# A change to a kernel

A Trainium2 kernel in raw Bass. Each change is traced through the code before it is run; then its result is given, and at the end why.

## The inputs

From the reference program:

~~~python
kernel_name = 'mk_xattn_ffn_d2_seqx_r8_f9e1e2'
~~~

The reference program's inputs, by name, type and shape:

~~~text
x: float32 [8, 128, 256]
ctx_2048: float32 [8, 128, 256]
L0_xattn_theta_w: float32 [64, 128]
L0_xattn_theta_b: float32 [64]
L0_xattn_phi_w: float32 [64, 128]
L0_xattn_phi_b: float32 [64]
L0_xattn_g_w: float32 [64, 128]
L0_xattn_g_b: float32 [64]
L0_xattn_ln_gamma: float32 [64, 256]
L0_xattn_ln_beta: float32 [64, 256]
L0_xattn_out_w: float32 [128, 64]
L0_xattn_out_b: float32 [128]
L0_ffn_w_gate: float32 [1024, 256]
L0_ffn_w_up: float32 [1024, 256]
L0_ffn_w_down: float32 [256, 1024]
L1_xattn_Wq: float32 [256, 256]
L1_xattn_bq: float32 [256]
L1_xattn_Wkv: float32 [256, 512]
L1_xattn_bkv: float32 [512]
L1_xattn_Wp: float32 [256, 256]
L1_xattn_bp: float32 [256]
L1_ffn_w1: float32 [1024, 256]
L1_ffn_b1: float32 [1024]
L1_ffn_gamma: float32 [1024]
L1_ffn_beta: float32 [1024]
L1_ffn_w2: float32 [256, 1024]
L1_ffn_b2: float32 [256]
~~~

## The kernel

This version passes the check below. Parts that the changes do not touch are left out, as marked.

~~~python
from contextlib import ExitStack
import numpy as np
import concourse.bass as bass
from concourse import mybir
ALU = mybir.AluOpType
ACT = mybir.ActivationFunctionType
AX = mybir.AxisListType
F32 = mybir.dt.float32
BF16 = mybir.dt.bfloat16
I16 = mybir.dt.int16
P = 128
T = 8
NP = T // 2
D = 256
F = 1024
FC = F // P
L = 64
H = 16
HD = D // H
NK = T * P
SLOT = 64
EPS = 1e-5
QMIN = 1e-8
LN255 = float(np.log(255.0))
TINY = 2.0 ** -100
U = T * H
RND_LAG = 2
MOVE_LAG = 3
DVE_MOVE_LAG = 4
TR_LAG = 5
AV_LAG = 7
O_LAG = 6
N_STAT_AT, N_APPLY_AT, N_TR_AT, Q_PROJ_AT, Q_TR_AT = 3, 4, 5, 6, 7
FIRST = 3
SCORES_AT = 10
PROJ_LAG = 9
TOKEN_BANKS = (0, 1, 6, 7)
MOVE_EVERY = 4
PAIR_BANK = (0, 2, 6, 0)
THPH_BANK = (0, 2, 6, 4)
G_BANK = (1, 3, 7, 5)
K_BANK = (4, 3, 4, 3)
K_TR_BANK = (5, 5, 7, 5, 7, 5, 7, 5)
GATE_BANKS = (4, 5, 0, 1)
UP_BANKS = (6, 7, 2, 3)
ROWS = ["bq", "bk", "bp", "b2"]
WIDE_ROWS = ["b1", "gamma", "beta"]
def projected_at(u):
    t, r = divmod(u - PROJ_LAG, H)
    return t - 1 if r == 0 and 1 <= t < T else None
def by_dve(u):
    return u % MOVE_EVERY == 0
def moved_by_dve(u):
    return u // MOVE_EVERY + 1
def build(nc, x, ctx_in, att_w, out_w, gam_bet, cols, ident, hada, blk, rows, wide_rows, w_gate, w_up, w_down,
          wq, wkv, wp, w1, w2, out):
    with ExitStack() as stack:
        def sb(name, shape, dt=F32):
            return stack.enter_context(nc.sbuf_tensor(name, shape, dt))
        def sem(name):
            return stack.enter_context(nc.semaphore(name))
        xs = sb("xs", [P, T, D])
        cx = sb("cx", [P, T, D])
        xc = sb("xc", [P, T, D])
        x1 = sb("x1", [P, T, D])
        xn = sb("xn", [P, T, D])
        x2, x3 = xc, xs
        attw = sb("attw", [P, 3 * L])
        outw = sb("outw", [P, P])
        gb = sb("gb", [P, 2, D])
        col = sb("col", [P, 6])
        idf = sb("idf", [P, P])
        idb = sb("idb", [P, P], BF16)
        h128 = sb("h128", [P, P])
        half_mean = sb("half_mean", [P, P])
        ones = sb("ones", [P, P])
        mhalf = sb("mhalf", [P, T])
        row = sb("row", [P, len(ROWS) * D])
        rowv = {n: row[:, D * i:D * i + D] for i, n in enumerate(ROWS)}
        wqs = sb("wqs", [P, 2, D])
        wkvs = sb("wkvs", [P, 2, 2 * D])
        wps = sb("wps", [P, 2, D])
        stage = sb("stage", [P, 2, 2 * F])
        tern = sb("tern", [P, 5, 2 * F], BF16)
        wint = sb("wint", [P, 2 * F], I16)
        wsum = sb("wsum", [P, 5])
        wmean = sb("wmean", [P, 5])
        wrec = sb("wrec", [P, 5])
        st = sb("st", [P, T, 2, 6])
        mv = sb("mv", [P, 4, T, 2])
        ve = sb("ve", [P, 4, T])
        rstd = sb("rstd", [P, 4, T])
        small = sb("small", [P, 24, T])
        am, amr, sd, fac, ymx, ycl, yrc, yqs, ydq, nmr = (small[:, i, :] for i in range(10))
        fsum, fneg, fsq, fvar, frs, fnrs = (small[:, i, :] for i in range(10, 16))
        ra = sb("ra", [P, 9 * 1024])
        prob = ra[:, 4096:6144].rearrange("p (b n) -> p b n", b=2)
        probT = ra[:, 6144:8192].rearrange("p (b n) -> p b n", b=2)
        kT = ra[:, 0:4096].bitcast(BF16).rearrange("p (j n) -> p j n", j=H // 2)
        qT = ra[:, 4096:8192].bitcast(BF16).rearrange("p (t j n) -> p t j n", t=T, j=H // 2)
        vq = ra[:, 8192:9216].bitcast(BF16).rearrange("p (t n) -> p t n", t=T)
        rb = sb("rb", [P, 12 * 1024])
        ctxT = rb[:, 0:2048].rearrange("p (c n) -> p c n", c=2)
        vT = rb[:, 2048:4096].rearrange("p (c n) -> p c n", c=2)
# ... lines 105 to 117 left out
        rq = [rb[:, b:b + 512].bitcast(BF16) for b in (9728, 10240, 7680)]
        rT = [rb[:, 10752 + 512 * b:11264 + 512 * b].bitcast(BF16) for b in range(3)]
        q4 = [rb[:, 4096 + 1024 * b:5120 + 1024 * b].bitcast(BF16) for b in range(2)]
        qz = [rb[:, 1024 * b:1024 * b + 1024].bitcast(BF16).rearrange("p (j e n) -> p j e n", e=2, n=P) for b in range(2)]
# ... lines 122 to 143 left out
        prc = sb("prc", [P, NP, 4])
        mvt = sb("mvt", [P, NP, 2])
        mst = sb("mst", [P, NP, 4])
        ka = sb("ka", [P, 2 * H])
        ks = sb("ks", [P, 2 * H])
        kr = sb("kr", [P, 2 * H])
        sq = sb("sq", [P, T, H])
        va = sb("va", [P, 3, 2])
        nm = sb("nm", [P, 3])
        eb = sb("eb", [P, 3])
        es = sb("es", [P, 2, H])
        er = sb("er", [P, H])
        ps = stack.enter_context(nc.psum_tensor("ps", [P, 8 * 512], F32))
        def bank(b, n=1):
            return ps[:, b * 512:(b + n) * 512]
        def bank16(b):
            return bank(b).bitcast(BF16)
        ld_x = [sem(f"ld_x{j}") for j in range(NP)]
        ld_c = [sem(f"ld_c{j}") for j in range(NP)]
        ld_att, ld_const, ld_row, ld_kvw, ld_qpw = (sem(n) for n in
                                                    ("ld_att", "ld_const", "ld_row", "ld_kvw", "ld_qpw"))
        ld_wide, ld_ident = sem("ld_wide"), sem("ld_ident")
        ld_w = [sem(f"ld_w{i}") for i in range(5)]
        out_done = sem("out_done")
        const_set = sem("const_set")
        idb_set = sem("idb_set")
        xc_set = sem("xc_set")
        dve_link = sem("dve_link")
        pool_link = sem("pool_link")
        ln_stats, ln_rstd, ln_out = sem("ln_stats"), sem("ln_rstd"), sem("ln_out")
        w_abs, w_tot, w_scale, w_int, w_tern = (sem(n) for n in ("w_abs", "w_tot", "w_scale", "w_int", "w_tern"))
        a_thph, a_g, a_thph_sb, a_g_sb = sem("a_thph"), sem("a_g"), sem("a_thph_sb"), sem("a_g_sb")
        a_sc, a_max, a_exp, a_norm, a_pT, a_pT_act, a_pT_dve = (
            sem(n) for n in ("a_sc", "a_max", "a_exp", "a_norm", "a_pT", "a_pT_act", "a_pT_dve"))
        a_tx, a_tx_sb, a_mom, a_avg, a_var, a_rstd, a_h, a_w, a_x1 = (
            sem(n) for n in ("a_tx", "a_tx_sb", "a_mom", "a_avg", "a_var", "a_rstd", "a_h", "a_w", "a_x1"))
        c_t, c_t_sb, k_ps, k_hat, k_hi, k_three, k_tr, k_tr_sb = (
            sem(n) for n in ("c_t", "c_t_sb", "k_ps", "k_hat", "k_hi", "k_three", "k_tr", "k_tr_sb"))
        k_zero = sem("k_zero")
        v_ps, v_sb, v_q, v_tr, v_tr_sb = (sem(n) for n in ("v_ps", "v_sb", "v_q", "v_tr", "v_tr_sb"))
        xq_done, xq_tr, xq_tr_sb = sem("xq_done"), sem("xq_tr"), sem("xq_tr_sb")
        d_diag, sb_ps, sb_done = sem("d_diag"), sem("sb_ps"), sem("sb_done")
        gu_ps, g_scaled, g_silu, gu_out, mix_sum, mix_dif = (
            sem(n) for n in ("gu_ps", "g_scaled", "g_silu", "gu_out", "mix_sum", "mix_dif"))
        y_ps, y_scale, y_int, y_bf, y_tr, y_tr_sb, dn_ps, x2_done = (
            sem(n) for n in ("y_ps", "y_scale", "y_int", "y_bf", "y_tr", "y_tr_sb", "dn_ps", "x2_done"))
        q_pad = [sem(f"q_pad{b}") for b in range(2)]
        qz_zero = sem("qz_zero")
        n_tr, n_tr_sb, q_ps, q_four, q_tr, q_tr_sb = (
            sem(n) for n in ("n_tr", "n_tr_sb", "q_ps", "q_four", "q_tr", "q_tr_sb"))
        q_quant = sem("q_quant")
        s_ps, s_max, s_bias, s_exp, s_round, s_tr, s_tr_dve, s_tr_act, s_av = (
            sem(n) for n in ("s_ps", "s_max", "s_bias", "s_exp", "s_round", "s_tr", "s_tr_dve", "s_tr_act", "s_av"))
        o_norm, o_tr, o_tr_sb, p_ps, x3_done, x2b = (
            sem(n) for n in ("o_norm", "o_tr", "o_tr_sb", "p_ps", "x3_done", "x2b"))
        f_ps, f_h, f_gelu, f_mean, f_sq, f_rstd, f_norm, f_gamma, f_scale, f_int, f_bf, f_tr, f_tr_sb, f_dn, f_out, x3b = (
            sem(n) for n in ("f_ps", "f_h", "f_gelu", "f_mean", "f_sq", "f_rstd", "f_norm", "f_gamma", "f_scale",
                             "f_int", "f_bf", "f_tr", "f_tr_sb", "f_dn", "f_out", "x3b"))
        wp_set = sem("wp_set")
        x_d = x.rearrange("b p d -> p b d")
        c_d = ctx_in.rearrange("b p d -> p b d")
        o_d = out.rearrange("b p d -> p b d")
        w_d = [w_gate, w_up, w_down, w1, w2]
        GATE, UP, DOWN, W1, W2 = range(5)
        def tokens(n):
            return xqb[:, n % 2, :] if n < NP else xq4[:, n - NP, :]
        def mixing(hf, level):
            src = (inter[:, hf, :, :], mixed, inter[:, hf, :, :])[level]
            dst = (mixed, inter[:, hf, :, :], mixes[hf])[level]
            split = dict(b=2, c=FC >> (level + 1))
            return tuple(v.rearrange("p (a b c) n -> p a b (c n)", **split) for v in (src, dst))
        def wslot(i):
            return stage[:, i % 2, :]
        def pair(buf, j):
            return buf[:, 2 * j:2 * j + 2, :]
        block = stack.enter_context(nc.Block())
        @block.sync
        def _(sp):
            sp.dma_start(attw[:, :], att_w).then_inc(ld_att, 16)
            for j in range(NP):
                sp.dma_start(pair(xs, j), pair(x_d, j)).then_inc(ld_x[j], 16)
                sp.dma_start(pair(cx, j), pair(c_d, j)).then_inc(ld_c[j], 16)
            sp.dma_start(wkvs[:, :, :], wkv).then_inc(ld_kvw, 16)
            for i in range(2):
                sp.dma_start(wslot(i), w_d[i]).then_inc(ld_w[i], 16)
            sp.dma_start(wqs[:, :, :], wq).then_inc(ld_qpw, 16)
            sp.dma_start(wps[:, :, :], wp).then_inc(ld_qpw, 16)
            for i in range(2, 5):
                sp.wait_ge(w_int, i - 1)
                sp.dma_start(wslot(i), w_d[i]).then_inc(ld_w[i], 16)
            sp.wait_ge(qz_zero, 1)
            for t in range(T):
                if t == T // 2:
                    sp.wait_ge(q_four, NP)
                    sp.dma_start(wide, wide_rows.to_broadcast([P, wide.shape[1]])).then_inc(ld_wide, 16)
                sp.wait_ge(q_tr_sb, t + 1)
                if t >= 2:
                    sp.wait_ge(s_ps, H * (t - 1))
                for e in range(2):
                    r = slice(SLOT * e, SLOT * e + SLOT)
                    sp.dma_start(qz[t % 2][r, :, e, :], qT[r, t, :, :]).then_inc(q_pad[t % 2], 16)
            for t in range(T):
                sp.wait_ge(f_out, t + 1)
                sp.dma_start(o_d[:, t, :], xn[:, t, :]).then_inc(out_done, 16)
            sp.wait_ge(out_done, 16 * T)
        @block.gpsimd
        def _(pool):
            link_n = [0]
            def link(ins):
                link_n[0] += 1
                ins.then_inc(pool_link, 1)
                pool.wait_ge(pool_link, link_n[0])
            def rsqrt(src, tmp, dst, n, done):
                link(nc.gpsimd.tensor_scalar(tmp, src, EPS, 1.0, ALU.add, ALU.mult))
                nc.gpsimd.tensor_tensor(dst, tmp, mhalf[:, 0:n], ALU.pow).then_inc(done, 1)
            def ln(stage_i, j):
                pool.wait_ge(ln_stats, NP * stage_i + j + 1)
                rsqrt(mv[:, stage_i, 2 * j:2 * j + 2, 1], ve[:, stage_i, 2 * j:2 * j + 2],
                      rstd[:, stage_i, 2 * j:2 * j + 2], 2, ln_rstd)
# ... lines 263 to 272 left out
            def latent_rstd(j):
                pool.wait_ge(a_var, j + 1)
                rsqrt(mst[:, j, 1:2], mst[:, j, 2:3], mst[:, j, 3:4], 1, a_rstd)
            def k_parts(j):
                v = k3[j % 2].rearrange("p (a s d) -> p a s d", s=4, d=HD)
                pool.wait_ge(k_hi, j + 1)
                h3 = kh.rearrange("p (a d) -> p a d", d=HD)
                r3 = kr1.rearrange("p (a d) -> p a d", d=HD)
                link(nc.gpsimd.tensor_tensor(r3, h3, v[:, :, 0, :], ALU.subtract))
                link(nc.gpsimd.tensor_copy(v[:, :, 1, :], r3))
                nc.gpsimd.tensor_tensor(v[:, :, 2, :], r3, v[:, :, 1, :], ALU.subtract).then_inc(k_three, 1)
# ... lines 284 to 309 left out
            def x2_bp(j):
                pool.wait_ge(x2_done, 2 * j + 2)
                pool.wait_ge(ld_row, 16)
                nc.gpsimd.tensor_tensor(pair(x1, j), pair(x2, j),
                                        rowv["bp"].unsqueeze(1).to_broadcast([P, 2, D]), ALU.add).then_inc(x2b, 1)
            for j in range(NP):
                ln(2, j)
                if j < NP - 1:
                    x2_bp(j)
            def x3_b2(t):
                pool.wait_ge(x3_done, t + 1)
                nc.gpsimd.tensor_tensor(x1[:, t, :], x3[:, t, :], rowv["b2"], ALU.add).then_inc(x3b, 1)
            for u in range(U):
# ... lines 323 to 326 left out
                if u == H:
                    x2_bp(NP - 1)
                if projected_at(u - 3) is not None:
                    x3_b2(projected_at(u - 3))
                tl = projected_at(u - 2)
                if tl is not None and tl % 2 == 1:
                    ln(3, tl // 2)
            def f_minus_mean(t):
                pool.wait_ge(f_gelu, t + 1)
                nc.gpsimd.tensor_scalar(fneg[:, t:t + 1], fsum[:, t:t + 1], -1.0 / F, None, ALU.mult).then_inc(f_mean, 1)
            def f_gammas(t):
                pool.wait_ge(f_norm, t + 1)
                pool.wait_ge(ld_wide, 16)
                nc.gpsimd.tensor_tensor(hw[t], hw[t], rowv["gamma"], ALU.mult).then_inc(f_gamma, 1)
            def f_rstds(t):
                pool.wait_ge(f_sq, t + 1)
                c = slice(t, t + 1)
                link(nc.gpsimd.tensor_scalar(fvar[:, c], fsq[:, c], 1.0 / F, EPS, ALU.mult, ALU.add))
                link(nc.gpsimd.tensor_tensor(frs[:, c], fvar[:, c], mhalf[:, 0:1], ALU.pow))
                nc.gpsimd.tensor_tensor(fnrs[:, c], frs[:, c], fneg[:, c], ALU.mult).then_inc(f_rstd, 1)
# ... lines 347 to 357 left out
        def _(act):
            A = nc.scalar.activation
# ... lines 360 to 365 left out
            act.wait_ge(ld_ident, 16)
            nc.scalar.activation(idb[:, :], idf[:, :], ACT.Copy).then_inc(idb_set, 1)
            def thph_out(j):
                act.wait_ge(a_thph, j + 1)
                act.wait_ge(ld_const, 80)
                b = bank(THPH_BANK[j])
                A(thph[:, j, 0:D], b[:, 0:D], ACT.Identity, bias=col[:, 0:1])
                A(thph[:, j, D:2 * D], b[:, D:2 * D], ACT.Identity, bias=col[:, 1:2]).then_inc(a_thph_sb, 1)
            def exps(j):
                act.wait_ge(a_max, j + 1)
                if j >= 2:
                    act.wait_ge(a_pT, j - 1)
                for i in range(4):
                    ins = A(prob[:, j % 2, D * i:D * i + D], bank(PAIR_BANK[j], 2)[:, D * i:D * i + D], ACT.Exp,
                            bias=nmax[:, j, i:i + 1], accum_out=psm[:, j, i:i + 1])
                ins.then_inc(a_exp, 1)
            def pT_out(j):
                act.wait_ge(a_pT, j + 1)
                if j >= 2:
                    act.wait_ge(a_tx, j - 1)
                A(probT[:, j % 2, 0:512], bank(PAIR_BANK[j]), ACT.Copy).then_inc(a_pT_act, 1)
            def tx_out(j):
                act.wait_ge(a_tx, j + 1)
                A(tx[:, j, :], bank(PAIR_BANK[j])[:, 0:D], ACT.Identity,
                  bias=col[:, 2:3]).then_inc(a_tx_sb, 1)
            def w_sums(i):
                act.wait_ge(ld_w[i], 16)
                A(tern[:, i, :], wslot(i), ACT.Abs, accum_out=wsum[:, i:i + 1]).then_inc(w_abs, 1)
            def w_round(i):
                act.wait_ge(w_scale, i + 1)
                if i >= 1:
                    act.wait_ge(w_tern, i)
                A(wint[:, :], wslot(i), ACT.Identity, scale=wrec[:, i:i + 1]).then_inc(w_int, 1)
            def ctxT_out(j):
                act.wait_ge(c_t, j + 1)
                A(ctxT[:, :, D * j:D * j + D], bank(4 + j % 2).rearrange("p (c n) -> p c n", c=2),
                  ACT.Copy).then_inc(c_t_sb, 1)
            def k_high(j):
                act.wait_ge(k_hat, j + 1)
                if j >= 2:
                    act.wait_ge(k_tr, 2 * (j - 1))
                act.wait_ge(k_zero, 2)
                v = k3[j % 2].rearrange("p (a s d) -> p a s d", s=4, d=HD)
                A(v[:, :, 0, :], kh.rearrange("p (a d) -> p a d", d=HD), ACT.Copy).then_inc(k_hi, 1)
            def kT_out(t):
                act.wait_ge(k_tr, t + 1)
                A(kT[:, :, P * t:P * t + P], bank16(K_TR_BANK[t]).rearrange("p (j n) -> p j n", j=H // 2),
                  ACT.Copy).then_inc(k_tr_sb, 1)
            def vT_out(c):
                act.wait_ge(v_ps, c + 1)
                A(vT[:, c, :], bank(4, 2), ACT.Identity, bias=col[:, 4 + c:5 + c]).then_inc(v_sb, 1)
# ... lines 417 to 441 left out
            kT_out(1)
            k_high(1)
            pT_out(3)
            w_round(1)
            tx_out(3)
            kT_out(2)
            kT_out(3)
            k_high(2)
            w_sums(2)
            kT_out(4)
            kT_out(5)
            k_high(3)
            w_sums(3)
            w_round(2)
            def sB_out(j):
                act.wait_ge(sb_ps, j + 1)
                A(sB[:, D * j:D * j + D], bank(j % 2)[:, 0:D], ACT.Identity,
                  scale=wmean[:, GATE:GATE + 1]).then_inc(sb_done, 1)
            def silu(n):
                act.wait_ge(g_scaled, n + 1)
                if n >= 2:
                    act.wait_ge(gu_out, n - 1)
                A(sl[:, n % 2, :], gs[:, n % 2, :], ACT.Silu).then_inc(g_silu, 1)
            def y_round(t):
                act.wait_ge(y_scale, t + 1)
                if t >= 2:
                    act.wait_ge(y_bf, t - 1)
                A(yi[:, t % 2, :], bank(2 * (t % 2), 2), ACT.Identity, scale=yqs[:, t:t + 1]).then_inc(y_int, 1)
            sB_out(0)
            kT_out(6)
            kT_out(7)
            sB_out(1)
            w_sums(4)
            sB_out(2)
            sB_out(3)
            for n in range(2 * FC):
                silu(n)
                if n in (3, 7):
                    w_round(3 if n == 3 else 4)
            def n_out(j):
                act.wait_ge(n_tr, j + 1)
                A(xn3T[:, :, D * j:D * j + D], bank(6).rearrange("p (c n) -> p c n", c=2),
                  ACT.Copy).then_inc(n_tr_sb, 1)
            def qT_out(t):
                act.wait_ge(q_tr, t + 1)
                A(qT[:, t, :, :], bank16(6).rearrange("p (j n) -> p j n", j=H // 2),
                  ACT.Copy).then_inc(q_tr_sb, 1)
            def o_out(t):
                act.wait_ge(o_tr, t + 1)
                if t >= 2:
                    act.wait_ge(p_ps, t - 1)
                A(oT[:, t % 2, :, :], bank(7 if t == T - 1 else 6)[:, 0:D].rearrange("p (c n) -> p c n", c=2),
                  ACT.Copy).then_inc(o_tr_sb, 1)
            def attention(u):
                if u < U:
                    t, h = divmod(u, H)
                    act.wait_ge(s_bias, u + 1)
                    if u >= 3:
                        act.wait_ge(s_round, u - 2)
                    if h == 0 and t >= 2:
                        act.wait_ge(o_norm, t - 1)
                    A(esc[u % 3], bank(2 * (u % 3), 2), ACT.Exp, bias=eb[:, u % 3:u % 3 + 1], scale=sq[:, t, h:h + 1],
                      accum_out=es[:, t % 2, h:h + 1]).then_inc(s_exp, 1)
                w = u - MOVE_LAG
                if 0 <= w < U and not by_dve(w):
                    act.wait_ge(s_tr, w + 1)
                    if w >= 3:
                        act.wait_ge(s_av, w - 2)
                    A(rT[w % 3].bitcast(F32), bank(6), ACT.Copy).then_inc(s_tr_act, 1)
                tp = projected_at(w + TR_LAG)
                if tp is not None:
                    o_out(tp)
            for t in range(T + 7):
                if t < T:
                    y_round(t)
                j = (t - N_TR_AT) // 2
                if (t - N_TR_AT) % 2 == 0 and 0 <= j < NP:
                    n_out(j)
                if t >= Q_TR_AT:
                    qT_out(t - Q_TR_AT)
                if 0 < t - SCORES_AT <= FIRST:
                    attention(t - SCORES_AT - 1)
            for u in range(FIRST, U + MOVE_LAG):
                attention(u)
            def gelu(t):
                act.wait_ge(f_h, t + 1)
                A(hw[t], hw[t], ACT.Gelu, accum_out=fsum[:, t:t + 1]).then_inc(f_gelu, 1)
            def f_squares(t):
                act.wait_ge(f_mean, t + 1)
                if t >= 1:
                    act.wait_ge(f_sq, t)
                A(squares, hw[t], ACT.Square, bias=fneg[:, t:t + 1], accum_out=fsq[:, t:t + 1]).then_inc(f_sq, 1)
            def f_normalise(t):
                act.wait_ge(f_rstd, t + 1)
                A(hw[t], hw[t], ACT.Identity, bias=fnrs[:, t:t + 1], scale=frs[:, t:t + 1]).then_inc(f_norm, 1)
            def f_round(t):
                act.wait_ge(f_scale, t + 1)
                if t >= 2:
                    act.wait_ge(f_bf, t - 1)
                A(yi[:, t % 2, :], hw[t], ACT.Identity, scale=yrc[:, t:t + 1]).then_inc(f_int, 1)
            for t in range(T + 3):
                if t < T:
                    gelu(t)
                if t == 0:
                    o_out(T - 1)
                if t >= 3:
                    f_round(t - 3)
                if 1 <= t <= T:
                    f_normalise(t - 1)
                if t < T:
                    f_squares(t)
        @block.vector
        def _(dve):
            V = nc.vector
            link_n = [0]
            def link(ins):
                link_n[0] += 1
                ins.then_inc(dve_link, 1)
                dve.wait_ge(dve_link, link_n[0])
            def ln_statistics(stage_i, j, src):
                for t in (2 * j, 2 * j + 1):
                    ins = V.bn_stats(st[:, t, 0, :], src[:, t, :])
                link(ins)
                for t in (2 * j, 2 * j + 1):
                    ins = V.bn_aggr(mv[:, stage_i, t, :], st[:, t, 0, :])
                ins.then_inc(ln_stats, 1)
            def ln_apply(stage_i, j, src):
                dve.wait_ge(ln_rstd, NP * stage_i + j + 1)
                for t in (2 * j, 2 * j + 1):
                    ins = V.tensor_scalar(xn[:, t, :], src[:, t, :], mv[:, stage_i, t, 0:1],
                                          rstd[:, stage_i, t:t + 1], ALU.subtract, ALU.mult)
                ins.then_inc(ln_out, 1)
            def a_g_out(j):
                dve.wait_ge(a_g, j + 1)
                V.tensor_copy(gsb[:, j, :], bank(G_BANK[j])[:, 0:D]).then_inc(a_g_sb, 1)
            def a_maximum(j):
                dve.wait_ge(a_sc, j + 1)
                V.tensor_reduce(nmax[:, j, :], bank(PAIR_BANK[j], 2).rearrange("p (i n) -> p i n", i=4), AX.X,
                                ALU.max, negate=True).then_inc(a_max, 1)
            def a_normalise(j):
                dve.wait_ge(a_exp, j + 1)
                link(V.reciprocal(prc[:, j, :], psm[:, j, :]))
                for i in range(4):
                    pr = prob[:, j % 2, D * i:D * i + D]
                    ins = V.tensor_scalar(pr, pr, prc[:, j, i:i + 1], None, ALU.mult)
                ins.then_inc(a_norm, 1)
            def a_pT_out(j):
                dve.wait_ge(a_pT, j + 1)
                if j >= 2:
                    dve.wait_ge(a_tx, j - 1)
                V.tensor_copy(probT[:, j % 2, 512:1024], bank(PAIR_BANK[j] + 1)).then_inc(a_pT_dve, 1)
            def a_moments(j):
                dve.wait_ge(a_tx_sb, j + 1)
                link(V.bn_stats(st[:, j, 1, :], tx[:, j, :]))
                link(V.bn_aggr(mvt[:, j, :], st[:, j, 1, :]))
                m = mvt[:, j, 0:1]
                V.scalar_tensor_tensor(out=mvt[:, j, 1:2], in0=m, scalar=m, in1=mvt[:, j, 1:2],
                                       op0=ALU.mult, op1=ALU.add).then_inc(a_mom, 1)
            def a_variance(j):
                dve.wait_ge(a_avg, j + 1)
                s = mst[:, j, :]
                link(V.tensor_copy(s[:, 0:2], bank(PAIR_BANK[j] + 1)[:, 0:2]))
                link(V.tensor_tensor(s[:, 2:3], s[:, 0:1], s[:, 0:1], ALU.mult))
                V.tensor_tensor(s[:, 1:2], s[:, 1:2], s[:, 2:3], ALU.subtract).then_inc(a_var, 1)
            def a_affine(j):
                dve.wait_ge(a_rstd, j + 1)
                dve.wait_ge(ld_const, 80)
                s = mst[:, j, :]
                link(V.scalar_tensor_tensor(out=hh[:, j, :], in0=tx[:, j, :], scalar=s[:, 0:1],
                                            in1=gb[:, 0, :], op0=ALU.subtract, op1=ALU.mult))
                link(V.scalar_tensor_tensor(out=tx[:, j, :], in0=hh[:, j, :], scalar=s[:, 3:4],
                                            in1=gb[:, 1, :], op0=ALU.mult, op1=ALU.add))
                V.tensor_scalar(hh[:, j, :], tx[:, j, :], 0.0, None, ALU.max).then_inc(a_h, 1)
            def a_residual(j):
                dve.wait_ge(a_w, j + 1)
                dve.wait_ge(xc_set, j + 1)
                V.scalar_tensor_tensor(out=pair(x1, j), in0=bank(PAIR_BANK[j], 2).rearrange("p (b n) -> p b n", b=2)[:, :, 0:D],
                                       scalar=col[:, 3:4], in1=pair(xc, j), op0=ALU.add,
                                       op1=ALU.add).then_inc(a_x1, 1)
            def quantise_rows(psum, bias, j, factor, scale, out_i):
# ... lines 622 to 625 left out
                link(V.tensor_scalar(scale, ka[:, :], factor / 127.0, QMIN, ALU.mult, ALU.max))
                link(V.reciprocal(kr[:, :], scale))
                if factor != 1.0:
                    link(V.tensor_scalar(kr[:, :], kr[:, :], factor, None, ALU.mult))
                return V.tensor_tensor(out_i.rearrange("p (a d) -> p a d", d=HD), kb3,
                                       kr[:, :].unsqueeze(2).to_broadcast([P, 2 * H, HD]), ALU.mult)
            def k_quant(j):
# ... lines 633 to 640 left out
            def v_quant(c):
                dve.wait_ge(v_sb, c + 1)
                link(V.tensor_reduce(va[:, 0, c:c + 1], vT[:, c, :], AX.X, ALU.max, apply_absolute_value=True))
                link(V.tensor_scalar(va[:, 1, c:c + 1], va[:, 0, c:c + 1], 1.0 / 127.0, QMIN, ALU.mult, ALU.max))
                link(V.reciprocal(va[:, 2, c:c + 1], va[:, 1, c:c + 1]))
                link(V.tensor_scalar(vi[:, c, :], vT[:, c, :], va[:, 2, c:c + 1], None, ALU.mult))
                V.tensor_scalar(vb[:, c, :], vi[:, c, :], 127.0, -127.0, ALU.min, ALU.max).then_inc(v_q, 1)
            def v_out(c):
                dve.wait_ge(v_tr, c + 1)
                V.tensor_copy(vq[:, :, P * c:P * c + P],
                              bank16(5).rearrange("p (t n) -> p t n", t=T)).then_inc(v_tr_sb, 1)
            def w_scales(i):
                dve.wait_ge(w_tot, i + 1)
                link(V.tensor_scalar(wmean[:, i:i + 1], bank(2)[:, i:i + 1], 1.0 / (D * F), EPS, ALU.mult, ALU.max))
                V.reciprocal(wrec[:, i:i + 1], wmean[:, i:i + 1]).then_inc(w_scale, 1)
            def w_clip(i):
                dve.wait_ge(w_int, i + 1)
                V.tensor_scalar(tern[:, i, :], wint[:, :], 1.0, -1.0, ALU.min, ALU.max).then_inc(w_tern, 1)
            def quantise_tokens(j, levels, n):
# ... lines 660 to 662 left out
                link(V.tensor_scalar(am[:, tj], am[:, tj], EPS, None, ALU.max))
                link(V.reciprocal(amr[:, tj], am[:, tj]))
                if 2 <= n < NP:
                    dve.wait_ge(xq_tr, n - 1)
# ... lines 667 to 674 left out
            def xqT_out(j, n, b):
                dve.wait_ge(xq_tr, n + 1)
                V.tensor_copy(xqT[:, :, D * j:D * j + D], b.rearrange("p (c n) -> p c n", c=2)).then_inc(xq_tr_sb, 1)
# ... lines 678 to 687 left out
            def x1_statistics(j):
                dve.wait_ge(a_x1, j + 1)
                ln_statistics(1, j, x1)
            def x1_tokens(j):
                ln_apply(1, j, x1)
                quantise_tokens(j, 128.0, j)
            def x_statistics(j):
                dve.wait_ge(ld_x[j], 16)
                ln_statistics(0, j, xs)
# ... lines 697 to 768 left out
            def g_scale(n):
                hf, c = divmod(n, FC)
                dve.wait_ge(gu_ps, n + 1)
                dve.wait_ge(sb_done, 2 * hf + 2)
                if n >= 2:
                    dve.wait_ge(g_silu, n - 1)
                V.tensor_tensor(gs[:, n % 2, :], bank(GATE_BANKS[n % 4]), sB[:, 512 * hf:512 * hf + 512],
                                ALU.mult).then_inc(g_scaled, 1)
            def gu_product(n):
                hf, c = divmod(n, FC)
                dve.wait_ge(g_silu, n + 1)
                if n == 0:
                    dve.wait_ge(k_tr, T)
                    dve.wait_ge(v_tr, 2)
                V.tensor_tensor(inter[:, hf, c, :], bank(UP_BANKS[n % 4]), sl[:, n % 2, :], ALU.mult).then_inc(gu_out, 1)
            def mix(hf, level):
                n = 3 * hf + level
                if level == 0:
                    dve.wait_ge(gu_out, FC * (hf + 1))
                if n >= 1:
                    dve.wait_ge(mix_sum, n)
                    dve.wait_ge(mix_dif, n)
                src, dst = mixing(hf, level)
                V.tensor_tensor(dst[:, :, 0], src[:, :, 0], src[:, :, 1], ALU.add).then_inc(mix_sum, 1)
            for n in range(2 * FC + 2):
                if n < 2 * FC:
                    g_scale(n)
                if n >= 2:
                    gu_product(n - 2)
                if n in (5, 9):
                    w_clip(3 if n == 5 else 4)
                if n in (FC + 1, FC + 4, FC + 7):
                    mix(0, (n - FC) // 3)
            mix(1, 0)
            def y_scales(t):
                dve.wait_ge(y_ps, t + 1)
                c = slice(t, t + 1)
                link(V.tensor_reduce(ymx[:, c], bank(2 * (t % 2), 2), AX.X, ALU.max, apply_absolute_value=True))
                link(V.tensor_scalar(ycl[:, c], ymx[:, c], fac[:, c], EPS, ALU.mult, ALU.max))
                V.tensor_scalar(ydq[:, c], ycl[:, c], wmean[:, DOWN:DOWN + 1], 1.0 / 128.0, ALU.mult, ALU.mult)
                link(V.reciprocal(yrc[:, c], ycl[:, c]))
                V.tensor_scalar(yqs[:, c], yrc[:, c], fac[:, c], 128.0, ALU.mult, ALU.mult).then_inc(y_scale, 1)
            def y_to_bf(t):
                dve.wait_ge(y_int, t + 1)
                if t >= 2:
                    dve.wait_ge(y_tr, t - 1)
                V.tensor_scalar(yb[:, t % 2, :], yi[:, t % 2, :], 127.0, None, ALU.min).then_inc(y_bf, 1)
            def yT_out(t):
                dve.wait_ge(y_tr, t + 1)
                if t >= 2:
                    dve.wait_ge(dn_ps, t - 1)
                V.tensor_copy(yT[:, t % 2, :], bank16(4)).then_inc(y_tr_sb, 1)
            def y_residual(t):
                dve.wait_ge(dn_ps, t + 1)
                V.scalar_tensor_tensor(out=x2[:, t, :], in0=bank(5)[:, 0:D], scalar=ydq[:, t:t + 1],
                                       in1=x1[:, t, :], op0=ALU.mult, op1=ALU.add).then_inc(x2_done, 1)
            def q_quant4(j):
                dve.wait_ge(q_ps, j + 1)
                link(quantise_rows(bank(7).rearrange("p (b n) -> p b n", b=2), rowv["bq"], j, 0.25,
                                   sq[:, 2 * j:2 * j + 2, :].rearrange("p t h -> p (t h)"), ki))
                if j >= 2:
                    dve.wait_ge(q_tr, 2 * (j - 1))
                v = q4[j % 2].rearrange("p (a s d) -> p a s d", s=4, d=HD)
                kq = ki.rearrange("p (a d) -> p a d", d=HD)
                for s in range(4):
                    ins = V.tensor_scalar(v[:, :, s, :], kq, 127.0, -127.0, ALU.min, ALU.max)
                ins.then_inc(q_four, 1)
            def scale_wp():
                dve.wait_ge(ld_qpw, 32)
                for k in range(2):
                    ins = V.tensor_scalar(wps[:, k, :], wps[:, k, :], va[:, 1, k:k + 1], None, ALU.mult)
                ins.then_inc(wp_set, 1)
            def o_scale(t):
                dve.wait_ge(s_av, H * t + H)
                if t >= 1:
                    dve.wait_ge(o_norm, t)
                link(V.reciprocal(er[:, :], es[:, t % 2, :]))
                V.tensor_tensor(osb[:, t, :].rearrange("p (h d) -> p h d", h=H),
                                bank(7)[:, 0:D].rearrange("p (h d) -> p h d", h=H),
                                er[:, :].unsqueeze(2).to_broadcast([P, H, HD]), ALU.mult).then_inc(o_norm, 1)
            def o_residual(t):
                dve.wait_ge(p_ps, t + 1)
                dve.wait_ge(x2b, t // 2 + 1)
                V.tensor_tensor(x3[:, t, :], bank(7 if t == T - 1 else 6)[:, 0:D], x1[:, t, :],
                                ALU.add).then_inc(x3_done, 1)
            def f_tokens(j):
                quantise_tokens(j, 127.0, NP + j)
                tj = slice(2 * j, 2 * j + 2)
                link(V.tensor_scalar(sd[:, tj], am[:, tj], wmean[:, W1:W1 + 1], 1.0 / 127.0, ALU.mult, ALU.mult))
            def attention(u):
                if u < U:
                    dve.wait_ge(s_ps, u + 1)
                    if u >= 3:
                        dve.wait_ge(s_bias, u - 2)
                    V.tensor_reduce(nm[:, u % 3:u % 3 + 1], bank(2 * (u % 3), 2), AX.X, ALU.max,
                                    negate=True).then_inc(s_max, 1)
                if projected_at(u - 1) is not None:
                    o_residual(projected_at(u - 1))
                w = u - DVE_MOVE_LAG
                if 0 <= w < U and by_dve(w):
                    dve.wait_ge(s_tr, w + 1)
                    if w >= 3:
                        dve.wait_ge(s_av, w - 2)
                    V.tensor_copy(rT[w % 3], bank16(6)).then_inc(s_tr_dve, 1)
                w = u - RND_LAG
                if 0 <= w < U:
                    dve.wait_ge(s_exp, w + 1)
                    if w >= 3:
                        dve.wait_ge(s_tr, w - 2)
                    V.tensor_scalar(rq[w % 3], esc[w % 3], 255.0, TINY, ALU.min, ALU.max).then_inc(s_round, 1)
                if u >= H + O_LAG and (u - O_LAG) % H == 0:
                    o_scale((u - O_LAG) // H - 1)
                tl = projected_at(u - 2)
                if tl is not None and tl % 2 == 1:
                    dve.wait_ge(x3_done, tl + 1)
                    ln_statistics(3, tl // 2, x3)
                tl = projected_at(u - 4)
                if tl is not None and tl % 2 == 1:
                    ln_apply(3, tl // 2, x3)
                tl = projected_at(u - 6)
                if tl is not None and tl % 2 == 1:
                    f_tokens(tl // 2)
            def at(t, first):
                j, odd = divmod(t - first, 2)
                return j if not odd and 0 <= j < NP else None
            for t in range(SCORES_AT + FIRST + 1):
                if 1 <= t <= T:
                    y_to_bf(t - 1)
                if t < T:
                    y_scales(t)
                if t < 2:
                    mix(1, t + 1)
                if 1 <= t <= T:
                    yT_out(t - 1)
                if 2 <= t < T + 2:
                    y_residual(t - 2)
                j = at(t, N_STAT_AT)
                if j is not None:
                    dve.wait_ge(x2_done, 2 * j + 2)
                    ln_statistics(2, j, x2)
                if at(t, N_APPLY_AT) is not None:
                    ln_apply(2, at(t, N_APPLY_AT), x2)
                if at(t, Q_PROJ_AT) is not None:
                    q_quant4(at(t, Q_PROJ_AT))
                if t == 1:
                    scale_wp()
                if 0 < t - SCORES_AT <= FIRST:
                    attention(t - SCORES_AT - 1)
            for u in range(FIRST, U + DVE_MOVE_LAG):
                attention(u)
            for j in (0, 1):
                xqT_out(j, NP + j, bank16(TOKEN_BANKS[j])[:, 0:512])
            dve.wait_ge(ld_wide, 16)
            def f_bias(t):
                dve.wait_ge(f_ps, t + 1)
                V.scalar_tensor_tensor(out=hw[t], in0=bank(2 + 2 * (t % 2), 2), scalar=sd[:, t:t + 1],
                                       in1=rowv["b1"], op0=ALU.mult, op1=ALU.add).then_inc(f_h, 1)
            def f_scales(t):
                dve.wait_ge(f_gamma, t + 1)
                link(V.tensor_tensor(hw[t], hw[t], rowv["beta"], ALU.add))
                c = slice(t, t + 1)
                link(V.tensor_reduce(ymx[:, c], hw[t], AX.X, ALU.max, apply_absolute_value=True))
                link(V.tensor_scalar(ycl[:, c], ymx[:, c], EPS, None, ALU.max))
                link(V.reciprocal(nmr[:, c], ycl[:, c]))
                V.tensor_scalar(fac[:, c], ycl[:, c], wmean[:, W2:W2 + 1], 1.0 / 127.0, ALU.mult, ALU.mult)
                V.tensor_scalar(yrc[:, c], nmr[:, c], 127.0, None, ALU.mult).then_inc(f_scale, 1)
            def f_to_bf(t):
                dve.wait_ge(f_int, t + 1)
                if t >= 2:
                    dve.wait_ge(f_tr, t - 1)
                V.tensor_scalar(yb[:, t % 2, :], yi[:, t % 2, :], 127.0, None, ALU.min).then_inc(f_bf, 1)
            def fT_out(t):
                dve.wait_ge(f_tr, t + 1)
                if t >= 2:
                    dve.wait_ge(f_dn, t - 1)
                V.tensor_copy(yT[:, t % 2, :], bank16(t % 2)).then_inc(f_tr_sb, 1)
            def f_residual(t):
                dve.wait_ge(f_dn, t + 1)
                dve.wait_ge(x3b, t + 1)
                V.scalar_tensor_tensor(out=xn[:, t, :], in0=bank(6 + t % 2)[:, 0:D],
                                       scalar=fac[:, t:t + 1], in1=x1[:, t, :], op0=ALU.mult,
                                       op1=ALU.add).then_inc(f_out, 1)
            for t in range(T + 5):
                if t < T:
                    f_bias(t)
                if t == 0:
                    o_scale(T - 1)
                    xqT_out(2, NP + 2, bank16(TOKEN_BANKS[2])[:, 0:512])
                    o_residual(T - 1)
                    dve.wait_ge(x3_done, T)
                    ln_statistics(3, NP - 1, x3)
                if t == 1:
                    ln_apply(3, NP - 1, x3)
                    f_tokens(NP - 1)
                if t == 3:
                    xqT_out(NP - 1, 2 * NP - 1, bank16(TOKEN_BANKS[NP - 1])[:, 0:512])
                if 2 <= t < T + 2:
                    f_scales(t - 2)
                if 3 <= t < T + 3:
                    f_to_bf(t - 3)
                if 4 <= t < T + 4:
                    fT_out(t - 4)
                if t >= 5:
                    f_residual(t - 5)
        @block.tensor
        def _(pe):
            M = nc.tensor.matmul
            TR = nc.tensor.transpose
            def project(j):
                if j == 0:
                    pe.wait_ge(ld_att, 16)
                pe.wait_ge(ld_c[j], 16)
                pe.wait_ge(ln_out, j + 1)
                if j == 3:
                    pe.wait_ge(c_t_sb, 3)
                b = bank(THPH_BANK[j])
                for i in range(2):
                    M(b[L * i:L * i + L, 0:D], attw[:, 0:L], cx[:, 2 * j + i, :], start=True, stop=True)
                for i in range(2):
                    ins = M(b[L * i:L * i + L, D:2 * D], attw[:, L:2 * L], xn[:, 2 * j + i, :], start=True, stop=True)
                ins.then_inc(a_thph, 1)
            def values1(j):
                if j == 3:
                    pe.wait_ge(c_t_sb, 4)
                g = bank(G_BANK[j])[:, 0:D]
                for i in range(2):
                    for s in range(2):
                        o = (2 * i + s) * L
                        ins = M(g[:, o:o + L], xn[:, 2 * j + i, P * s:P * s + P], attw[:, 2 * L:3 * L],
                                start=True, stop=True)
                ins.then_inc(a_g, 1)
            def scores1(j):
                pe.wait_ge(a_thph_sb, j + 1)
                pe.wait_ge(a_g_sb, j + 1)
                if j == 3:
                    pe.wait_ge(a_x1, 1)
                b = bank(PAIR_BANK[j], 2)
                for i in range(2):
                    r = slice(L * i, L * i + L)
                    for s in range(2):
# ... lines 1009 to 1031 left out
            def average(j):
                pe.wait_ge(a_mom, j + 1)
                pe.wait_ge(ld_const, 80)
                M(bank(PAIR_BANK[j] + 1)[:, 0:2], half_mean[:, :], mvt[:, j, :], start=True,
                  stop=True).then_inc(a_avg, 1)
            def project_out(j):
                pe.wait_ge(a_h, j + 1)
                for i in range(2):
                    r = slice(L * i, L * i + L)
                    ins = M(bank(PAIR_BANK[j] + i)[:, 0:D], outw[r, :], hh[r, j, :], start=True, stop=True)
                ins.then_inc(a_w, 1)
# ... lines 1043 to 1114 left out
            def k_transposes(j):
                for t in (2 * j, 2 * j + 1):
                    if t == 0:
                        pe.wait_ge(v_tr_sb, 2)
                    if t == 2:
                        pe.wait_ge(a_x1, 3)
                    head_transposes(t, k3[j % 2], bank16(K_TR_BANK[t]), k_three, k_tr_sb, t if t < 3 else t - 1, k_tr)
            def w_total(i):
                pe.wait_ge(w_abs, i + 1)
                pe.wait_ge(const_set, 1)
                if i == 0:
                    pe.wait_ge(a_x1, 2)
                else:
                    pe.wait_ge(w_scale, i)
                M(bank(2)[:, i:i + 1], ones[:, :], wsum[:, i:i + 1], start=True, stop=True).then_inc(w_tot, 1)
# ... lines 1130 to 1211 left out
            def wide_transposes(t, ready, freed, ring, b, done):
                pe.wait_ge(ready, t + 1)
                if t >= ring:
                    pe.wait_ge(freed, t + 1 - ring)
                for c in range(FC):
                    ins = TR(b[:, P * c:P * c + P], yb[:, t % 2, P * c:P * c + P], idb[:, :])
                ins.then_inc(done, 1)
            def down(t, w, ready, freed, ring, b, done):
                pe.wait_ge(ready, t + 1)
                if t >= ring:
                    pe.wait_ge(freed, t + 1 - ring)
                for c in range(FC):
                    ins = M(b, yT[:, t % 2, P * c:P * c + P], tern[:, w, D * c:D * c + D], start=(c == 0),
                            stop=(c == FC - 1))
                ins.then_inc(done, 1)
# ... lines 1227 to 1233 left out
            def bank_6_read():
                if in_bank_6[0] > 0:
                    pe.wait_ge(n_tr_sb, in_bank_6[0])
                if in_bank_6[1] > 0:
                    pe.wait_ge(q_tr_sb, in_bank_6[1])
# ... lines 1239 to 1258 left out
            def q_transposes(t):
                bank_6_read()
                head_transposes(t, q4[(t // 2) % 2], bank16(6), q_four, None, 0, q_tr)
                in_bank_6[1] += 1
            def scores(u):
# ... lines 1264 to 1271 left out
                if u >= 3:
                    pe.wait_ge(s_exp, u - 2)
                for hf in range(2):
                    ins = M(bank(2 * (u % 3) + hf), qz[t % 2][:, h // 2, h % 2, :], kT[:, h // 2, 512 * hf:512 * hf + 512],
                            start=True, stop=True)
                ins.then_inc(s_ps, 1)
            def moved(u):
                if by_dve(u):
                    pe.wait_ge(s_tr_dve, moved_by_dve(u))
                else:
                    pe.wait_ge(s_tr_act, u + 1 - moved_by_dve(u))
            def round_transposes(u):
                pe.wait_ge(s_round, u + 1)
                if projected_at(u + TR_LAG - 1) is not None:
                    pe.wait_ge(x3_done, projected_at(u + TR_LAG - 1) + 1)
                elif u >= 1:
                    moved(u - 1)
                for c in range(T):
                    ins = TR(bank16(6)[:, P * c:P * c + P], rq[u % 3][:, P * c:P * c + P], idb[:, :])
                ins.then_inc(s_tr, 1)
            def attend(u):
                t, h = divmod(u, H)
                moved(u)
                if h == 0 and t >= 1:
                    pe.wait_ge(o_norm, t)
                for c in range(T):
                    ins = M(bank(7)[:, HD * h:HD * h + HD], rT[u % 3][:, P * c:P * c + P],
                            vq[:, c, HD * h:HD * h + HD], start=(c == 0), stop=(c == T - 1))
                ins.then_inc(s_av, 1)
            def o_transposes(t):
                pe.wait_ge(o_norm, t + 1)
                for c in range(2):
                    ins = TR(bank(7 if t == T - 1 else 6)[:, P * c:P * c + P], osb[:, t, P * c:P * c + P], idf[:, :])
                ins.then_inc(o_tr, 1)
            def o_project(t):
                pe.wait_ge(o_tr_sb, t + 1)
                for k in range(2):
                    ins = M(bank(7 if t == T - 1 else 6)[:, 0:D], oT[:, t % 2, k, :], wps[:, k, :], start=(k == 0),
                            stop=(k == 1))
                ins.then_inc(p_ps, 1)
            def widen(t):
                pe.wait_ge(xq_tr_sb, NP + t // 2 + 1)
# ... lines 1314 to 1320 left out
            def at(t, first):
                j, odd = divmod(t - first, 2)
                return j if not odd and 0 <= j < NP else None
            for t in range(Q_TR_AT + T):
                if t < T:
                    hadamard(t)
                if at(t, Q_PROJ_AT) is not None:
                    q_project(at(t, Q_PROJ_AT))
                if 1 <= t <= T:
# ... lines 1330 to 1332 left out
                if 2 <= t < T + 2:
                    down(t - 2, DOWN, y_tr_sb, x2_done, 1, bank(5)[:, 0:D], dn_ps)
                if at(t, N_TR_AT) is not None:
                    n_transposes(at(t, N_TR_AT))
                if t >= Q_TR_AT:
# ... lines 1338 to 1344 left out
            for u in range(FIRST, U + AV_LAG):
                if u < U:
                    scores(u)
                if projected_at(u - 1) is not None:
                    o_project(projected_at(u - 1))
                if u == U + 3:
                    pe.wait_ge(s_exp, U)
                    for j in (0, 1):
                        token_transposes(j, NP + j, bank16(TOKEN_BANKS[j])[:, 0:512])
                if u == U + 5:
                    pe.wait_ge(w_tern, 5)
                    widen(0)
                if 0 <= u - TR_LAG < U:
                    round_transposes(u - TR_LAG)
                if 0 <= u - AV_LAG < U:
                    attend(u - AV_LAG)
                if projected_at(u) is not None:
                    moved(u - TR_LAG)
                    o_transposes(projected_at(u))
            token_transposes(2, NP + 2, bank16(TOKEN_BANKS[2])[:, 0:512])
            o_transposes(T - 1)
# ... lines 1366 to 1377 left out
def kernel(**inputs):
# ... lines 1379 to 1382 left out
    def chunks(w, n):
        return np.ascontiguousarray(w.reshape(n, P, -1).transpose(1, 0, 2))
    def twice(v):
        return np.concatenate([v, v], axis=0)
    had = np.array([[1.0]], f32)
    for _ in range(7):
# ... lines 1389 to 1413 left out
    args = [nc.dram_tensor(k, v.shape, mybir.dt.from_np(v.dtype), kind="ExternalInput").ap() for k, v in arrays.items()]
    out = nc.dram_tensor("out", (T, P, D), F32, kind="ExternalOutput").ap()
    build(nc, *args, out)
    r = run_bass_kernel_spmd(nc, [arrays], core_ids=[0])
    return r.results[0]["out"]
~~~

## The check

Each version is built for the chip and then run in the instruction-level simulator with its race detector on. The run must end, and the outputs must be finite and agree with the reference within bounds. A version can fail by a data race, a semaphore race, a deadlock, NaN or inf, wrong values, a read of memory that it has not written, or a refusal by the build. The simulator fills memory that was never written with NaN and refuses most reads of bytes that still belong to an earlier tile.

## Change 1, to the kernel above

~~~diff
--- before.py
+++ after.py
@@ -29,10 +29,11 @@
 DVE_MOVE_LAG = 4
 TR_LAG = 5
 AV_LAG = 7
-O_LAG = 6
+O_LAG = 5
 N_STAT_AT, N_APPLY_AT, N_TR_AT, Q_PROJ_AT, Q_TR_AT = 3, 4, 5, 6, 7
 FIRST = 3
 SCORES_AT = 10
+SUM_LAG = 3
 PROJ_LAG = 9
 TOKEN_BANKS = (0, 1, 6, 7)
 MOVE_EVERY = 4
@@ -48,6 +49,8 @@
 def projected_at(u):
     t, r = divmod(u - PROJ_LAG, H)
     return t - 1 if r == 0 and 1 <= t < T else None
+def late(u):
+    return projected_at(u + TR_LAG - 1) is not None
 def by_dve(u):
     return u % MOVE_EVERY == 0
 def moved_by_dve(u):
@@ -194,8 +197,8 @@
         q_quant = sem("q_quant")
         s_ps, s_max, s_bias, s_exp, s_round, s_tr, s_tr_dve, s_tr_act, s_av = (
             sem(n) for n in ("s_ps", "s_max", "s_bias", "s_exp", "s_round", "s_tr", "s_tr_dve", "s_tr_act", "s_av"))
-        o_norm, o_tr, o_tr_sb, p_ps, x3_done, x2b = (
-            sem(n) for n in ("o_norm", "o_tr", "o_tr_sb", "p_ps", "x3_done", "x2b"))
+        o_inv, o_norm, o_tr, o_tr_sb, p_ps, x3_done, x2b = (
+            sem(n) for n in ("o_inv", "o_norm", "o_tr", "o_tr_sb", "p_ps", "x3_done", "x2b"))
         f_ps, f_h, f_gelu, f_mean, f_sq, f_rstd, f_norm, f_gamma, f_scale, f_int, f_bf, f_tr, f_tr_sb, f_dn, f_out, x3b = (
             sem(n) for n in ("f_ps", "f_h", "f_gelu", "f_mean", "f_sq", "f_rstd", "f_norm", "f_gamma", "f_scale",
                              "f_int", "f_bf", "f_tr", "f_tr_sb", "f_dn", "f_out", "x3b"))
@@ -492,6 +495,11 @@
                     act.wait_ge(p_ps, t - 1)
                 A(oT[:, t % 2, :, :], bank(7 if t == T - 1 else 6)[:, 0:D].rearrange("p (c n) -> p c n", c=2),
                   ACT.Copy).then_inc(o_tr_sb, 1)
+            def move(w):
+                act.wait_ge(s_tr, w + 1)
+                if w >= 3:
+                    act.wait_ge(s_av, w - 2)
+                A(rT[w % 3].bitcast(F32), bank(6), ACT.Copy).then_inc(s_tr_act, 1)
             def attention(u):
                 if u < U:
                     t, h = divmod(u, H)
@@ -502,12 +510,11 @@
                         act.wait_ge(o_norm, t - 1)
                     A(esc[u % 3], bank(2 * (u % 3), 2), ACT.Exp, bias=eb[:, u % 3:u % 3 + 1], scale=sq[:, t, h:h + 1],
                       accum_out=es[:, t % 2, h:h + 1]).then_inc(s_exp, 1)
+                if late(u - MOVE_LAG - 1):
+                    move(u - MOVE_LAG - 1)
                 w = u - MOVE_LAG
-                if 0 <= w < U and not by_dve(w):
-                    act.wait_ge(s_tr, w + 1)
-                    if w >= 3:
-                        act.wait_ge(s_av, w - 2)
-                    A(rT[w % 3].bitcast(F32), bank(6), ACT.Copy).then_inc(s_tr_act, 1)
+                if 0 <= w < U and not by_dve(w) and not late(w):
+                    move(w)
                 tp = projected_at(w + TR_LAG)
                 if tp is not None:
                     o_out(tp)
@@ -838,11 +845,14 @@
                 for k in range(2):
                     ins = V.tensor_scalar(wps[:, k, :], wps[:, k, :], va[:, 1, k:k + 1], None, ALU.mult)
                 ins.then_inc(wp_set, 1)
+            def o_sums(t):
+                dve.wait_ge(s_exp, H * t + H)
+                if t >= 1:
+                    dve.wait_ge(o_norm, t)
+                V.reciprocal(er[:, :], es[:, t % 2, :]).then_inc(o_inv, 1)
             def o_scale(t):
                 dve.wait_ge(s_av, H * t + H)
-                if t >= 1:
-                    dve.wait_ge(o_norm, t)
-                link(V.reciprocal(er[:, :], es[:, t % 2, :]))
+                dve.wait_ge(o_inv, t + 1)
                 V.tensor_tensor(osb[:, t, :].rearrange("p (h d) -> p h d", h=H),
                                 bank(7)[:, 0:D].rearrange("p (h d) -> p h d", h=H),
                                 er[:, :].unsqueeze(2).to_broadcast([P, H, HD]), ALU.mult).then_inc(o_norm, 1)
@@ -862,8 +872,6 @@
                         dve.wait_ge(s_bias, u - 2)
                     V.tensor_reduce(nm[:, u % 3:u % 3 + 1], bank(2 * (u % 3), 2), AX.X, ALU.max,
                                     negate=True).then_inc(s_max, 1)
-                if projected_at(u - 1) is not None:
-                    o_residual(projected_at(u - 1))
                 w = u - DVE_MOVE_LAG
                 if 0 <= w < U and by_dve(w):
                     dve.wait_ge(s_tr, w + 1)
@@ -878,6 +886,10 @@
                     V.tensor_scalar(rq[w % 3], esc[w % 3], 255.0, TINY, ALU.min, ALU.max).then_inc(s_round, 1)
                 if u >= H + O_LAG and (u - O_LAG) % H == 0:
                     o_scale((u - O_LAG) // H - 1)
+                if u >= H + SUM_LAG and (u - SUM_LAG) % H == 0:
+                    o_sums((u - SUM_LAG) // H - 1)
+                if projected_at(u) is not None:
+                    o_residual(projected_at(u))
                 tl = projected_at(u - 2)
                 if tl is not None and tl % 2 == 1:
                     dve.wait_ge(x3_done, tl + 1)
~~~

### Trace

1. The hunks in order.
 - Constants: `O_LAG` 6 to 5, new `SUM_LAG = 3`.
 - New `late(u)`: `projected_at(u + TR_LAG - 1)` is not None.
 - New semaphore `o_inv`.
 - ACT: the copy of bank 6 into `rT[w % 3]` becomes `move(w)`. A late w moves one trip later, at u - 4 instead of u - 3.
 - DVE `o_sums(t)`: the reciprocal of `es[:, t % 2, :]` into `er`, incrementing `o_inv`. `o_scale` loses its link and its `o_norm` wait, and waits on `o_inv`.
 - DVE `attention`: `o_residual` leaves the middle of trip u-1 match. It now sits after the round and after `o_scale` and `o_sums`, with `projected_at(u)`.

2. Index values. `projected_at(u)` is set for u = 25, 41, ..., 105, giving 0..6. So `late(w)` holds for w = 21, 37, ..., 117. Each is 1 mod 4, so `by_dve(w)` is false and no tile is moved by both engines. The late move runs at ACT u = 25, ..., 121, inside `range(FIRST, U + MOVE_LAG)`. Negative arguments give t below 1, hence None. Each w is moved exactly once.

3. Does the count in `moved` still name the right copy? At ACT u=24, w=21 is skipped. At u=25, `move(21)` comes first and then `move(22)`. The order 19, 21, 22, 23 is kept. `moved(21)` waits for 21+1-6 = 16, and the non-DVE tiles among 0..21 number 22-6 = 16. `moved(22)` waits for 17. The counts match.

4. Does `o_sums` run once per tile? (u-3) % 16 == 0 with u >= 19 gives u = 19, 35, ..., 131. The loop is `range(FIRST, U + DVE_MOVE_LAG)`, ending at 131, so `o_sums(7)` is its last trip. `o_scale` runs at 21, 37, ..., 117 for t = 0..6; 133 is outside, and `o_scale(T - 1)` follows in the tail. Its `wait_ge(o_inv, 8)` is met by the reciprocal at u=131. No tile lacks its `er`.

5. Races on `es` and `er`. The read of `es` follows `wait_ge(s_exp, H * t + H)`, which covers all sixteen accumulator outputs of tile t. ACT reuses that half at tile t+2 after `act.wait_ge(o_norm, t - 1)` in that tile's numbering, which is t+1 here. `o_norm` t+1 comes after `o_scale(t)`, which waited for `o_inv` t+1. The `es` read is therefore ordered. The write of `er` waits for `o_norm` t, the end of the previous reader; the read waits for `o_inv` t+1. The vector page of the Trainium skill says program order does not make a same-engine read-after-write safe; the `o_inv` wait supplies that order. Dropping `o_norm` from `o_scale` leaves nothing bare, because `o_sums(t)` held it and signals afterwards.

6. Can the earlier `o_scale(0)` at DVE u=21 block for ever? It needs `s_av` 16, from `attend(15)` at PE u=22.
 - PE `scores(22)` needs `s_exp` 20, so `exp(19)`. That needs `s_bias` 20 and `s_round` 17. DVE has already issued maxima through 21 and rounds through 19.
 - `round_transposes(17)` needs `s_round` 18 and `moved(16)`. Tile 16 is copied by DVE at u=20, before this point.
 - `attend(15)` needs `moved(15)`, done at ACT u=18.
 The chain closes. At u=37 it is the same: `attend(31)` at PE u=38 needs `s_exp` 36, `s_round` 34 and `moved(32)` from DVE u=36. At u=117, `attend(111)` at PE u=118 needs `moved(112)` from DVE u=116. The left-out lines of `scores` are unseen and unchanged.

7. Can `o_residual(0)` at DVE u=25 block for ever? It needs `p_ps` 1, from PE u=26.
 - Before it, PE u=25 does `scores(25)` (`s_exp` 23), `round_transposes(20)` (`s_round` 21, `moved(19)`), `attend(18)`, then `moved(20)` and `o_transposes(0)`. `moved(20)` needs the DVE copy at u=24, already issued; that copy waits for `s_tr` 21, given earlier in the same PE trip.
 - `o_transposes(0)` needs `o_norm` 1, from DVE u=21.
 - ACT `o_out(0)` is at u=23 (u-3+5 = 25), after `exp(23)`, which needs `s_round` 21. Its `o_tr` wait is met at PE u=25.
 - PE u=26 `scores(26)` needs `s_exp` 24, which is `exp(23)`. Then `o_project(0)` needs `o_tr_sb` 1.
 - DVE has done maximum 25 and round 23 before the residual; round 23 waits for `s_exp` 24 and `s_tr` 21, both met.
 `x2b` comes from Pool's earlier work, at latest u=16. No cycle appears.

8. Does the delayed `move(21)` close a cycle? ACT u=25 first does `exp(25)`, needing `s_bias` 26 and `s_round` 23. Maximum 25 is at the top of DVE trip 25, before the residual wait, and round 22 is at DVE u=24. `move(21)` needs `s_tr` 22, from PE u=26 after `x3_done` 1, and `s_av` 19, from PE u=25. PE u=27 `scores(27)` needs only `s_exp` 25, which is `exp(24)`, issued before the move. `round_transposes(22)` then waits on `moved(21)`, and `move(22)` waits on `s_tr` 23 after it. DVE u=26 round 24 needs `s_exp` 25 and `s_tr` 22. All are earlier events. The last case, w=117 at ACT u=121, has the same offsets.

9. Bank 6 sharing. Around PE u=25 the users are: transposes 20, DVE copy 20, `o_transposes(0)` after `moved(20)`, the ACT read, `o_project(0)` after `o_tr_sb`, the DVE residual after `p_ps`, transposes 21 after `x3_done` 1, then the ACT copy after `s_tr` 22. `move(22)` waits for `s_tr` 23, and transposes 23 wait on `moved(22)`. No two engines overlap. Bank 7: the read in `o_scale` waits on `s_av` 16(t+1), and `attend(16)` waits on `o_norm` 1, so the earlier position changes nothing.

10. `rT` and followers. `move(21)` writes `rT[0]`, last read by `attend(18)`, covered by `s_av` 19. Pool's `x3_b2(0)` at u=28 rewrites x1 after `x3_done` 1, which follows the residual's read. `ln_statistics(3, 0)` at DVE u=43 waits on `x3_done` 2, produced at u=41. `projected_at(u)` at u=105 still yields tile 6, and tile 7 stays in the tail.

11. Tail. `o_sums(7)` at u=131 waits on `s_exp` 128 and on `o_norm` 7, from u=117. PE at U+5 needs `xq_tr_sb`, which DVE gives after its loop; `o_sums(7)` does not depend on that. `s_av` 128 comes at PE u=134, after `widen(0)`, and DVE reaches `o_scale(7)` only after `xqT_out` 0 and 1 and the issue of `f_bias(0)`. No cycle is added.

12. Legality. `reciprocal` keeps its old operands. The printed semaphores plus one come to roughly 131, below the 256 on the core, of which some are reserved. Arithmetic is unchanged.

13. Weighing: no fault was found. The riskiest new access is the residual's read of bank 6 one trip earlier, closed by `dve.wait_ge(p_ps, t + 1)` and by PE's `x3_done` wait in `round_transposes`. The forecast is that the version passes, with the left-out waits in `scores` as the remaining doubt.

Verdict before the run: it passes the check (chance of passing: 93 in 100).

### Result

The version passed the check.

## Why change 1 passed

A near version failed with a data race:

~~~text
RaceCondition: Single-core race (core 0)
READ(er) without proper synchronization with prior op WRITE(er) which is DVE instruction #736, but this READ is only synchronized with DVE instructions through #733.
Prior Instruction I-3400 : DVE Reciprocal wait:S[o_norm]>=7 out=[dt.float32@er_set:[[16, 128], [1, 16]]] in=[dt.float32@es_set+16:[[32, 128], [1, 16]]]  update:S[o_inv]++1
Current Instruction I-3403 : DVE TensorTensor wait:S[o_inv]>=8 out=[dt.float32@rb_set+3840:[[12288, 128], [1, 256]]] in=[dt.float32@ps_set+3584:[[4096, 128], [1, 256]], dt.float32@er_set:[[16, 128], [1, 16], [0, 16]]] op=AluOpType.mult  update:S[o_norm]++1
~~~

From that version to this one:

~~~diff
--- before.py
+++ after.py
@@ -965,5 +965,4 @@
                     f_bias(t)
                 if t == 0:
-                    o_sums(T - 1)
                     o_scale(T - 1)
                     xqT_out(2, NP + 2, bank16(TOKEN_BANKS[2])[:, 0:512])
~~~

`er` could most easily have lost its ordering at the last tile. `o_scale(t)` waits on the count `dve.wait_ge(o_inv, t + 1)`, which names the right reciprocal only if `o_sums` runs exactly once per tile. Here `(u - SUM_LAG) % H == 0` with `u >= H + SUM_LAG` holds at u = 19, 35, ..., 131. `range(FIRST, U + DVE_MOVE_LAG)` ends at 131, so the loop already issues `o_sums(7)`. The tail then issues only `o_scale(T - 1)`, whose wait for 8 covers the last write of `er`.

The near version also had `o_sums(T - 1)` in the tail. `o_inv` was brought to 8 by the loop's call, and the second reciprocal, I-3400, raises it to 9. I-3403 waits for only 8, so it is not ordered after I-3400; the message says its read of `er` is synchronized only through #733, not #736. `wait:S[o_norm]>=7` on I-3400 does not order it before the later read.

The deciding rule is that a count wait covers only the increments needed to reach it. This follows from the code and the message. The vector page adds that program order does not make a same-engine read-after-write safe. The second reciprocal would rewrite the same values from the same `es` half; its effect on a chip is not run.

The trace in hindsight. The forecast was right. Step 4 decided it: `o_sums(7)` runs at u=131, the last loop trip, and only `o_scale(T - 1)` remains for the tail; step 5 supplied the ordering of `er`.
Step 2 is false in "for u = 25, 41, ..., 105, giving 0..6": the values run to 121, and 105 gives 5. Its late list 21 to 117 is correct.
Step 10 is false in "at u=105 still yields tile 6": it yields 5, and tile 6 comes at u=121, still inside the DVE loop.
Steps 6 and 11 leaned partly on left-out lines, `scores` and `widen`. The pass settles in the simulator the doubt about the waits in `scores`.

To carry over. When a reciprocal or similar producer is split off from its consumer and signalled by a count, enumerate every call in the loop and the tail: a duplicate call lets the consumer's wait be met by the earlier increment.
